# A change to a kernel

A Trainium2 kernel in raw Bass. Each change is traced through the code before it is run; then its result is given, and at the end why.

## The inputs

From the reference program:

~~~python
kernel_name = 'mk_gnn_preln_d4_gnn_r32_7fdc14'
~~~

The reference program's inputs, by name, type and shape:

~~~text
x: float32 [3125, 128]
src: int32 [53125]
dst: int32 [53125]
edge_type_8: int32 [53125]
edge_weight: float32 [53125]
L0_gnn_W1: float32 [128, 128]
L0_gnn_W2: float32 [128, 128]
L0_gnn_a_s: float32 [128]
L0_gnn_a_t: float32 [128]
L1_gnn_weight: float32 [4, 128, 128]
L1_gnn_w_comp: float32 [8, 4]
L1_gnn_root_weight: float32 [128, 128]
L1_gnn_bias: float32 [128]
L2_gnn_W1: float32 [128, 128]
L2_gnn_b1: float32 [128]
L2_gnn_g1: float32 [128]
L2_gnn_be1: float32 [128]
L2_gnn_W2: float32 [128, 128]
L2_gnn_b2: float32 [128]
L2_gnn_g2: float32 [128]
L2_gnn_be2: float32 [128]
L3_gnn_Wq1: float32 [128, 128]
L3_gnn_bq1: float32 [128]
L3_gnn_Wk1: float32 [128, 128]
L3_gnn_bk1: float32 [128]
L3_gnn_Wv1: float32 [128, 128]
L3_gnn_bv1: float32 [128]
L3_gnn_We1: float32 [1, 128]
L3_gnn_Ws1: float32 [128, 128]
L3_gnn_bs1: float32 [128]
L3_gnn_Wq2: float32 [128, 128]
L3_gnn_bq2: float32 [128]
L3_gnn_Wk2: float32 [128, 128]
L3_gnn_bk2: float32 [128]
L3_gnn_Wv2: float32 [128, 128]
L3_gnn_bv2: float32 [128]
L3_gnn_We2: float32 [1, 128]
L3_gnn_Ws2: float32 [128, 128]
L3_gnn_bs2: float32 [128]
~~~

## The kernel

This version passes the check below. Parts that the changes do not touch are left out, as marked.

~~~python
import concourse.bass as bass
from concourse import mybir
from contextlib import ExitStack
class Tally:
    def __init__(self, sem):
        self.sem, self.n, self.at = sem, 0, None
    def enter(self, i, per):
        self.at = (i, per, self.n)
    def leave(self, trips):
        _, per, start = self.at
        self.n, self.at = start + per * trips, None
    def leave_iteration(self):
        assert self.n - self.at[2] == self.at[1], (self.n - self.at[2], self.at[1])
    def step(self, instruction):
        instruction.then_inc(self.sem, 1)
        self.n += 1
        return self.value()
    def value(self):
        return self.n if self.at is None else self.at[0] * self.at[1] + self.n
def gnn_stack_kernel(nc, A, out):
    f32, bf16, i32, u32 = mybir.dt.float32, mybir.dt.bfloat16, mybir.dt.int32, mybir.dt.uint32
    ALU, ACT, AX = mybir.AluOpType, mybir.ActivationFunctionType, mybir.AxisListType
    ds = bass.ds
    N, D = A["x"].shape
    E = A["src"].shape[0]
    P = 128
    TPG, GPC = 4, 8
    TPC = TPG * GPC
    NCH = -(-E // (P * TPC))
    T = NCH * TPC
    EP = T * P
    NB = 2 * -(-(N + P) // (2 * P))
    NP = NB * P
    NBK = -(-N // P)
    NV = NBK * P
# ... lines 36 to 42 stand in the diff
    LRING = 19
    LONE = 12
    BANK, STEP, NBANK = 512, 512 - P, 8
    LAST = (NBANK - 1) * STEP
    TOP = NBANK * STEP
    assert TOP < N <= LAST + BANK <= NV
    HEADS, HD = 4, D // 4
    NREL, NBASE = A["L1_gnn_w_comp"].shape
# ... lines 51 to 59 left out
    NSLOT = 5
    assert NP % NCH == 0 and NCH * TPC * P - E < P and TPC * HEADS == P
    ctx = ExitStack()
    with ctx:
        ctx.enter_context(nc.allow_non_contiguous_dma(reason="columns of a few vectors, and one value for each window"))
        def sb(name, shape, dt=f32):
            return ctx.enter_context(nc.sbuf_tensor(name, shape, dt))
        def sem(name):
            return ctx.enter_context(nc.semaphore(name))
        def dram(name, shape, dt=f32):
# ... lines 70 to 80 left out
        hT = sb("h_transposed", [P, NP])
        numS = sb("sums_transposed", [P, N + SPAN])
        extS = sb("extra_sums_transposed", [8, N + SPAN])
        numT, extT = numS[:, 0:NP], extS[:, 0:NP]
        ring = sb("gathered_rows", [P, RSLOTS[1] * TPG * 2 * D])
        ident = sb("identity", [P, P])
        iota_j = sb("iota_window", [P, P])
        zeros_w = sb("zero_weights", [P, P], bf16)
# ... lines 89 to 95 stand in the diff
        fpen = sb("start_penalty", [P, NCH, P], bf16)
        bpen = sb("end_penalty_reversed", [P, NCH, P], bf16)
        prefF = sb("start_seen_penalty", [P, NCH, P], bf16)
        prefB = sb("end_ahead_penalty", [P, NCH, P], bf16)
        penF_row = sb("tile_penalty_forward", [1, NCH, HEADS, TPC + 1], bf16)
        penB_row = sb("tile_penalty_backward_reversed", [1, NCH, HEADS, TPC], bf16)
# ... lines 102 to 108 stand in the diff
        prod = sb("query_key_products", [P, 2, TPG * D])
        msg = sb("messages", [P, 2, TPG, D])
        STa = sb("window_distance", [P, 2, TPG * P], bf16)
        ST = sb("node_edge_onehot", [P, 2, TPG * P])
        drow_sb = sb("dst_in_window_row", [P, 2, 2 * TPG * P], bf16)
        qwin = sb("query_window", [P, QS, TPG, 132])
# ... lines 115 to 118 left out
        pe8 = sb("edge_factors", [P, 2, 8, TPC])
# ... lines 120 to 122 left out
        M2s = sb("segment_max_backward", [P, P])
# ... lines 124 to 140 left out
        Wr = sb("relation_weights", [P, NREL, D])
        rootW = sb("root_weight", [P, D])
        G1T = sb("gcn_w1_transposed", [P, P])
        G2T = sb("gcn_w2_transposed", [P, P])
# ... lines 145 to 147 left out
        bq = [sb(f"query_key_value_bias_{i}", [P, 388]) for i in range(2)]
        Wsk = [sb(f"skip_weight_{i}", [P, D]) for i in range(2)]
        WeH8 = [sb(f"edge_weight_by_head_{i}", [P, 8]) for i in range(2)]
# ... lines 151 to 161 stand in the diff
        at_ones = LRING * TPG * D
        at_part = RSLOTS[1] * TPG * 2 * D - NP
        at_stage = at_part - 4096
        assert at_ones + (LONE - 8) * TPG * P <= at_part and RSLOTS[0] * TPG * 132 <= RSLOTS[1] * TPG * 2 * D
# ... lines 166 to 170 left out
        more_ones = ring[:, at_ones:at_ones + (LONE - 8) * TPG * P].rearrange("p (g n) -> p g n", n=TPG * P)
        Sl = ([Sb[:, i].rearrange("p t j -> p (t j)") for i in range(SBN)] + [prod[:, i, :] for i in range(2)]
              + [ST[:, i, :] for i in range(2)] + [msg[:, 0].rearrange("p t d -> p (t d)")]
# ... lines 174 to 179 stand in the diff
                           for a, n in ((0, 6), (6, 2), (8, 8)))
        tmpA = msg[:, 1, :, :]
        tmpB = msg[:, 0, :, :]
        basisW = prod[:, 1, :].rearrange("p (b d) -> p b d", d=D)
        wqT = ST[:, 0, 0:2 * P].rearrange("p (q d) -> p q d", d=P)
        blkT = msg[:, 1, 0:2, :]
        iota_i = hrow[:, 0, :].bitcast(i32)
# ... lines 187 to 189 left out
        vbuf = ring[:, 6144:6144 + 2 * NCH * P + T + NG]
        tile_f, span_f = (vbuf[0:1, 2 * NCH * P + a:2 * NCH * P + a + n] for a, n in ((0, T), (T, NG)))
# ... lines 192 to 197 left out
        banks = ctx.enter_context(nc.psum_tensor("banks", [P, NBANK * BANK], f32))
# ... lines 199 to 202 left out
        QXf = [banks[:, BANK * (4 + 2 * i):BANK * (6 + 2 * i)] for i in range(2)]
        QX = [q.rearrange("p (t w) -> p t w", w=256) for q in QXf]
        by_bank = banks[:].rearrange("p (i n) -> p i n", n=BANK)
# ... lines 206 to 219 left out
        S = {n: sem(n) for n in names}
        gathered = [sem(f"gathered{g}") for g in range(max(RSLOTS))]
        lgathered = [sem(f"linear_gathered{g}") for g in range(LRING)]
        qwin_in = [sem(f"qwin_in{g}") for g in range(QS)]
# ... lines 224 to 229 left out
        STORE, TOTAL, OF_BLOCK = [], [], []
        count = [0] * NSLOT
        for n in range(6):
            slots = min(NSLOT, 4096 // (TABW[n] * GROUPS[n][0]))
            b0, groups, of = 0, [], {}
            for gi, m in enumerate(GROUPS[n]):
                slot = gi % slots
# ... lines 237 to 244 left out
        STG = [0, NBK, 2 * NBK, 3 * NBK, 3 * NBK + (NBK + 1) // 2, 4 * NBK + (NBK + 1) // 2]
        CH = [(q, min(q + 512, NV)) for q in range(0, NV, 512)]
        NCHK = len(CH)
        def staged_rows(n, b):
            slot, b0, m, before = STORE[n][OF_BLOCK[n][b]]
# ... lines 250 to 252 left out
        ATT = [dict(k=0, H=1, table=att0_d, width=132, win=q0_d, ww=4, v0=0),
               dict(k=1, H=HEADS, table=kv_d, width=2 * D, win=q_d, ww=132, v0=D),
               dict(k=2, H=HEADS, table=kv_d, width=2 * D, win=q_d, ww=132, v0=D)]
        LIN = [dict(k=0, table=rel_d, idx=relI), dict(k=1, table=gcn_d, idx=srcI), dict(k=2, table=gcn_d, idx=srcI)]
        ORDER = ["att0", "lin0", "lin1", "lin2", "att1", "att2"]
        att_base = lambda a: a["k"] * NG
        last_step = NG + LAG + 2
        def in_slot(s, ring_size):
            return s // ring_size + 1
        def landed(k, s):
            slot = s % RSLOTS[k]
            before = sum(-(-(NG - slot) // RSLOTS[j]) for j in range(k) if slot < RSLOTS[j])
            return 16 * TPG * (before + in_slot(s, RSLOTS[k]))
# ... lines 266 to 271 stand in the diff
            return [engine.snap(r, donate=True, min_val=0, max_val=top) for r in held]
        @block.sync
        def _(sp):
# ... lines 275 to 283 left out
            for name, to in (("src", src_in.bitcast(i32)), ("edge_type_8", type_in.bitcast(i32)), ("edge_weight", ew_in)):
# ... lines 285 to 288 left out
                sp.dma_start(to[rows:rows + 1, NCH - 1, 0:E - full - rows * P],
                             A[name][full + rows * P:E].unsqueeze(0)).then_inc(S["edges_loaded"], 16)
            sp.wait_ge(S["dst_copied"], 16)
            sp.wait_ge(S["pads_stored"], 32)
            for j in range(3):
                v = dpad[j:j + EP].rearrange("(c t p) -> t c p", t=TPC, p=P)
                for h in range(HEADS):
                    sp.dma_start(dst3[j].bitcast(i32)[TPC * h:TPC * h + TPC], v).then_inc(S["dst_loaded"], 16)
            bv = dpad[1:EP + 1].rearrange("(c t p) -> t c p", t=TPC, p=P)
            sp.dma_start(base_col.bitcast(i32), bv[:, :, 0]).then_inc(S["dst_loaded"], 16)
            sp.dma_start(baseI[:], dpad[1:EP + 1].rearrange("(g q) -> g q", q=P)[:, 0].unsqueeze(0)).then_inc(S["dst_loaded"], 16)
            sp.dma_start(nbI[:], dpad[0:EP].rearrange("(c q) -> c q", q=TPC * P)[:, 0].unsqueeze(0)).then_inc(S["dst_loaded"], 16)
# ... lines 301 to 310 left out
            def store_tables(n, parts):
                for slot, b0, m, _ in STORE[n]:
                    if n == 3:
                        sp.wait_ge(S["staged"], STG[3] + (b0 + m + 1) // 2)
                        sp.wait_ge(S["staged_odd"], (b0 + m) // 2)
                    else:
                        sp.wait_ge(S["staged"], STG[n] + b0 + m)
                    at = slot * GROUPS[n][0] * TABW[n]
                    rows = stage[:, at:at + m * TABW[n]].rearrange("p (b w) -> p b w", w=TABW[n])
                    for table, width, off in parts:
                        sp.dma_start(table[b0 * P:(b0 + m) * P, :].rearrange("(b p) d -> p b d", p=P),
                                     rows[:, :, off:off + width]).then_inc(S[f"tstored{slot}"], 16)
            def tables_stored(n):
                for slot in range(NSLOT):
                    sp.wait_ge(S[f"tstored{slot}"], TOTAL[n][slot])
            def attention_inputs(a):
                b, k = att_base(a), a["k"]
                def row_inputs(s):
                    half = s // 2 % 2
                    if s >= 4:
                        sp.wait_ge(S["st_ready"], b + s - 2)
# ... lines 332 to 340 stand in the diff
                    for t in range(TPG):
                        sp.dma_start(qwin[:, s % QS, t, 0:a["ww"]], a["win"][ds(bases[t], P), :]).then_inc(qwin_in[s % QS], 16)
            store_tables(0, [(att0_d, 132, 0), (q0_d, 4, 129)])
            sp.wait_ge(S["stored0"], 16)
            tables_stored(0)
            sp.wait_ge(S["spans_ready"], 1)
# ... lines 347 to 362 left out
        def _(pool):
            own = Tally(S["pool_own"])
            pool.memset(xN[:, FULLB:NB, :], 0.0).then_inc(S["x_zeroed"], 1)
            pool.memset(pads_sb[0:1, 0:1], -1)
            pool.memset(pads_sb[0:1, 1:1 + P], N).then_inc(S["consts_ready"], 1)
# ... lines 368 to 385 left out
            def attention_gathers(n, a):
                for slot in range(NSLOT):
                    pool.wait_ge(S[f"tstored{slot}"], TOTAL[n][slot])
                slots = RSLOTS[a["k"]]
                for s in range(NG):
                    if s >= slots:
                        pool.wait_ge(S["msg_ready"], att_base(a) + s - slots + 1)
# ... lines 393 to 397 left out
            def linear_gathers(n, p):
                for slot in range(NSLOT):
                    pool.wait_ge(S[f"tstored{slot}"], TOTAL[n][slot])
                for k in range(NG):
                    K = NG * p["k"] + k
                    if k >= LRING:
                        pool.wait_ge(S["rows_used"], K - LRING + 1)
                    for t in range(TPG):
# ... lines 406 to 408 left out
                        ).then_inc(lgathered[K % LRING], 16)
            def edge_parts(j):
                pool.wait_ge(S["part_ready"], j + 1)
                for b0, b1 in ((0, 1), (1, 3), (3, 6), (6, 10), (10, 15), (15, 20), (20, NBK)):
# ... lines 413 to 418 left out
                    pool.wait_ge(own.sem, own.value())
                    last = pool.tensor_tensor(part, part, brow[:, 1 + j, :].unsqueeze(1).broadcast_to([P, m, D]), ALU.add)
                    if j == 1:
                        own.step(last)
                        pool.wait_ge(own.sem, own.value())
# ... lines 424 to 428 left out
            pool.wait_ge(S["deg_psum"], 13)
# ... lines 430 to 432 left out
            pool.wait_ge(S["hT_all"], 2 * NCHK)
# ... lines 434 to 443 left out
        def _(act):
            own = Tally(S["act_own"])
            act.wait_ge(S["consts_ready"], 1)
            act.dma_start(dpad[0:1].unsqueeze(0), pads_sb[0:1, 0:1]).then_inc(S["pads_stored"], 16)
            act.dma_start(dpad[E + 1:EP + 2].unsqueeze(0), pads_sb[0:1, 1:EP + 2 - E]).then_inc(S["pads_stored"], 16)
# ... lines 449 to 477 left out
            act.copy(R0[:, 0:D], QXf[1][:, 0:D])
            act.copy(R0[:, D:D + 2], QXf[1][:, 3 * D:3 * D + 2]).then_inc(S["r0_ready"], 1)
            act.copy(G1T[:], QXf[1][:, D:2 * D])
            act.copy(G2T[:], QXf[1][:, 2 * D:3 * D])
            act.copy(wqT.rearrange("p a b -> p (a b)"), QXf[1][:, 512:768]).then_inc(S["wT_used"], 1)
            act.wait_ge(S["wmul_ready"], 1)
            for q in range(2):
                act.mul(Rq[q][:, 2 * D:3 * D], Rq[q][:, 2 * D:3 * D], SC)
                act.mul(Rq[q][:, 3 * D:3 * D + 4], QXf[0][:, 512 + 4 * q:516 + 4 * q], SC)
# ... lines 487 to 492 stand in the diff
                act.activation(rstd[:, s:e], mv[:, s:e, 1], ACT.Sqrt, bias=eps_t[:]).then_inc(S["sqrt_done"], 1)
            def normed(b, m):
                act.wait_ge(S["norm_ready"], NBT * m + next(j for j in range(NBT) if b < BATCH[j][1]) + 1)
                if b >= 2:
                    act.wait_ge(S["hT_psum"], NBK * m + b - 1)
                act.activation(hrow[:, b % 2, :], xN[:, b, :], ACT.Relu, bias=nbias[:, b:b + 1], scale=rstd[:, b:b + 1]
                               ).then_inc(S["h_row"], 1)
            def turned(b, m):
                act.wait_ge(S["hT_psum"], NBK * m + b + 1)
                act.copy(hT[:, b * P:(b + 1) * P], HP[b % 2][:, 0:P]).then_inc(S["hT_block"], 1)
            def stage_table(b, n):
                to, slot, before = staged_rows(n, b)
                act.wait_ge(S["tab_psum"], NBK * n + b + 1)
                act.wait_ge(S[f"tstored{slot}"], before)
                if n == 0:
                    act.copy(to[:, 0:132], QXf[b % 2][:, 0:132]).then_inc(S["tab_kept"], 1)
                elif n == 1:
                    act.copy(to, QXf[b % 2][:, 0:NREL * D]).then_inc(S["staged"], 1)
                else:
                    act.activation(to, QXf[b % 2][:, 0:D], ACT.Copy, scale=dinvN[:, b:b + 1]).then_inc(S["staged"], 1)
# ... lines 513 to 523 left out
            def attention(a):
                k, b, cb, H = a["k"], att_base(a), a["k"] * NCH, a["H"]
                L3 = k > 0
                def targets(s):
                    half = s // 2 % 2
                    if s % 2 == 0:
                        act.wait_ge(S[f"drow_in{half}"], 16 * (k * (NG // 4) + s // 4 + 1))
# ... lines 531 to 537 stand in the diff
                    if L3:
                        g = s % GPC
                        act.wait_ge(S["k_used"], (k - 1) * NG + s + 1)
                        act.copy(qwe[:, s // GPC % 2, :, TPG * g:TPG * (g + 1)].rearrange("p h t -> p t h"),
                                 QX[s % 2][:, :, D:D + HEADS]).then_inc(S["qwe_kept"], 1)
                def exponentials(c):
                    act.wait_ge(S["am_ready"], cb + c + 1)
                    rws = H if L3 else 2
                    act.activation(pe8[:, c % 2, 0:rws, :], am[:, 0:rws, :], ACT.Exp).then_inc(S["p_ready"], 1)
                    act.wait_ge(S["fac_psum"], cb + c + 1)
# ... lines 548 to 563 stand in the diff
            act.activation(dinvN[:, 0:NBK], exN[:, 0:NBK, 2], ACT.Sqrt, bias=1.0).then_inc(S["deg_sqrt"], 1)
            norm_tables(1, 1)
            for j in range(13):
# ... lines 567 to 572 stand in the diff
                act.activation(squares, numT[:, 0:N], ACT.Square, bias=small[:, 2:3], accum_out=small[:, 3:4]
                               ).then_inc(S["gsum_ready"], 1)
                act.wait_ge(S["gsum_psum"], 2 * j + 2)
                act.activation(small[:, 4:5], MTB[:, 1:2], ACT.Sqrt, bias=eps_t[:], scale=1.0 / (N * D)).then_inc(S["gsqrt_done"], 1)
                act.wait_ge(S["gsq_ready"], 2 * j + 2)
# ... lines 578 to 583 stand in the diff
            for q in range(NCHK):
                for b in range(CH[q][0] // P, CH[q][1] // P):
                    if b % 2 == 0:
# ... lines 587 to 592 stand in the diff
            norm_tables(3, 4)
            attention(ATT[1])
            for b in range(NBK):
                turned(b, 4)
            attention(ATT[2])
        @block.vector
        def _(dve):
            d = Tally(S["dve"])
            def then(ins):
                dve.wait_ge(d.sem, d.step(ins))
            def tt(o, x, y, op):
                return dve.tensor_tensor(o, x, y, op)
            dve.wait_ge(S["consts_ready"], 5)
            dve.tensor_copy(iota_j[:], iota_i)
            then(dve.tensor_copy(small[:, 15:16], iota_pi[:]))
            dve.tensor_scalar(neg_iota_p[:], small[:, 15:16], -1.0, None, ALU.mult)
            dve.tensor_scalar(ident[:], iota_j[:], small[:, 15:16], None, ALU.is_equal).then_inc(S["ident_ready"], 1)
            dve.memset(ones_f[:], 1.0)
            then(dve.memset(headmask[:], 0.0))
# ... lines 612 to 618 stand in the diff
            dve.wait_ge(S["weights_in1"], 16 * NWEIGHTS)
            for q in range(2):
                dve.tensor_scalar(hrow[:, q, :], ones_f[:], wecol[:, 2 + q:3 + q], None, ALU.mult)
                dve.tensor_scalar(WeH8[q][:, 4:8], headmask[:], wecol[:, q:q + 1], None, ALU.mult).then_inc(S["we_ready"], 1)
            dve.wait_ge(S["dst_loaded"], NDL)
            i3 = [x.bitcast(i32) for x in dst3]
            dve.tensor_scalar(baseI[:], baseI[:], TOP, None, ALU.min)
            then(dve.tensor_scalar(base_col.bitcast(i32), base_col.bitcast(i32), TOP, None, ALU.min))
            then(tt(dst_rel, i3[1][0:TPC], base_col.bitcast(i32).unsqueeze(2).broadcast_to([TPC, NCH, P]), ALU.subtract))
            dve.tensor_copy(drow_out, dst_rel)
            tt(dst3[0], i3[1], i3[0], ALU.not_equal)
            then(tt(dst3[2], i3[1], i3[2], ALU.not_equal))
            dve.tensor_scalar(nbI[:], nbI[:], 0, None, ALU.max)
            dve.tensor_scalar(cont_row[:], dst3[0][0:1, :, 0], -1.0, 1.0, ALU.mult, ALU.add).then_inc(S["lanes_ready"], 1)
# ... lines 633 to 643 left out
            dve.tensor_copy(tile_offI[:], tile_f).then_inc(S["spans_ready"], 1)
# ... lines 645 to 649 left out
            dve.tensor_copy(startP[:], NU[1][:, 0:T]).then_inc(S["idx_ready"], 2)
# ... lines 651 to 664 left out
            dve.tensor_scalar(R0[:, 131:132], R0[:, 130:131], 0.2, None, ALU.mult).then_inc(S["r0_ready"], 1)
# ... lines 666 to 679 left out
            def turned(b, m, n):
                dve.wait_ge(S["hT_psum"], NBK * m + b + 1)
                if n == 0:
# ... lines 683 to 686 left out
                    dve.tensor_copy(blkT[:, b % 2, :], HP[b % 2][:, 0:P]).then_inc(S["hT_block"], 1)
                else:
                    dve.tensor_copy(hT[:, b * P:(b + 1) * P], HP[b % 2][:, 0:P]).then_inc(S["hT_block"], 1)
            def kept_rows(b):
                to, slot, before = staged_rows(0, b)
                dve.wait_ge(S["tab_kept"], b + 1)
                dve.tensor_copy(wx[:, b, :], QXf[b % 2][:, 0:D])
                tt(to[:, 132:133], to[:, 130:131], to[:, 131:132], ALU.max).then_inc(S["staged"], 1)
            def stage_table(b, n):
                to, slot, before = staged_rows(n, b)
                dve.wait_ge(S["tab_psum"], NBK * n + b + 1)
                dve.wait_ge(S[f"tstored{slot}"], before)
                if n == 3:
                    dve.tensor_scalar(to, QXf[b % 2][:, 0:D], dinvN[:, b:b + 1], None, ALU.mult).then_inc(S["staged_odd"], 1)
                else:
                    tt(to, QXf[b % 2][:, 0:388], bq[n - 4][:], ALU.add).then_inc(S["staged"], 1)
            def new_rows(b, f):
# ... lines 704 to 711 left out
                elif f == 1:
                    tt(tmpA[:, b % 2, :], o, brow[:, 0, :], ALU.add).then_inc(S["fin_used"], 1)
                    dve.wait_ge(S["fin_used"], NBK + b + 1)
                    then(dve.scalar_tensor_tensor(xb, tmpA[:, b % 2, :], 0.0, xb, ALU.max, ALU.add))
                else:
                    tt(xb, o, xb, ALU.add).then_inc(S["fin_used"], 1)
# ... lines 718 to 737 left out
            def attention(a):
                k, b, cb, H = a["k"], att_base(a), a["k"] * NCH, a["H"]
                L3 = k > 0
                LN = P
                kb = (k - 1) * NG
                ex = 8 if L3 else 3
                for slot in range(NSLOT):
                    dve.wait_ge(S[f"tstored{slot}"], TOTAL[(0, 4, 5)[k]][slot])
# ... lines 746 to 750 left out
                def products(s):
                    dve.wait_ge(S["expand_done"], b + s + 1)
                    dve.wait_ge(gathered[s % RSLOTS[k]], landed(k, s))
                    tt(prod[:, s % 2, :].rearrange("p (t w) -> p t w", w=D), QX[s % 2][:, :, 0:D],
                       rows_of(a, s)[:, :, 0:D], ALU.mult).then_inc(S["k_used"], 1)
                def head_sums(s):
                    g = s % GPC
                    dve.wait_ge(S["k_used"], kb + s + 1)
# ... lines 759 to 761 left out
                def add_sums(s):
# ... lines 763 to 766 left out
                    if s % GPC == 0:
                        dve.wait_ge(S["rescaled"], cb + s // GPC + 1)
                    elif not L3 or s + LAG >= NG:
                        dve.wait_ge(S["ex_used"], b + s)
                    tt(numS[:, w], numS[:, w], NU[s % 2][:], ALU.add).then_inc(S["nu_used"], 1)
                    dve.wait_ge(S["ex_ready"], b + s + 1)
                    tt(extS[0:ex, w], extS[0:ex, w], MTB[0:ex, 0:SPAN], ALU.add).then_inc(S["ex_used"], 1)
                def messages(s):
# ... lines 775 to 784 stand in the diff
                    if L3:
                        dve.wait_ge(S["qwe_kept"], kb + GPC * c + GPC)
                        then(tt(am[:], qwe[:, c % 2], ewP[:, c * TPC:(c + 1) * TPC].unsqueeze(1).broadcast_to([P, HEADS, TPC]), ALU.mult))
                        tt(alpha[:], am[:], alphax[:], ALU.add).then_inc(S["alpha_ready"], 1)
                    else:
                        dve.wait_ge(S["expand_done"], b + GPC * c + GPC)
                        for g in range(GPC):
                            dve.wait_ge(gathered[(GPC * c + g) % RSLOTS[k]], landed(k, GPC * c + g))
                        qx = self_scores(c)
                        at = GPC * c % RSLOTS[k] * TPG
# ... lines 795 to 797 left out
                        tt(alphax[:, 0, :], alpha[:, 0, :], qx[:, :, 3], ALU.max).then_inc(S["alpha_ready"], 1)
# ... lines 799 to 816 left out
                def segment_maxima(c):
# ... lines 818 to 820 left out
                    tt(Ms[0:LN, :], Ms[0:LN, :], M2s[0:LN, :], ALU.max).then_inc(S["M_ready"], 1)
                def below_maxima(c):
# ... lines 823 to 835 left out
                    dve.tensor_scalar((delta_ext3 if L3 else delta_ext0)[:, 0:2 * H].rearrange("p (a h) -> p a h", h=H), dl,
                                      cont_row[:, c:c + 1], None, ALU.mult).then_inc(S["delta_ready"], 1)
# ... lines 838 to 845 left out
                def rescale(c):
                    shared, = load_values(dve, nbI[0:1, c:c + 1], f"shared_{k}_{c}", 1, N)
                    dve.wait_ge(S["fac_ready"], cb + c + 1)
                    if c:
                        dve.wait_ge(S["ex_used"], b + GPC * c)
                    w = ds(shared, 1)
                    dve.tensor_scalar(numT[:, w], numT[:, w], facs[:, 0:1], None, ALU.mult)
                    dve.tensor_scalar(extT[0:ex, w], extT[0:ex, w], facs[0:ex, 1:2], None, ALU.mult).then_inc(S["rescaled"], 1)
                FIRST = {0: scores, 1: row_scans, 2: below_maxima}
                SECOND = {0: tile_scans, 1: segment_maxima, 2: factors, LAG - GPC: rescale}
                for s in range(last_step):
                    c, r = divmod(s - GPC, GPC)
                    if L3 and 0 <= s - 1 < NG:
                        head_sums(s - 1)
                    if 0 <= s - 1 - LAG < NG:
                        add_sums(s - 1 - LAG)
                    if L3 and s < NG:
# ... lines 863 to 865 left out
                    if 0 <= s + 1 - LAG < NG:
                        messages(s + 1 - LAG)
                    if r in SECOND and 0 <= c < NCH:
                        SECOND[r](c)
# ... lines 870 to 895 stand in the diff
            def relation_sums():
                dve.tensor_copy(numT[:, 0:TOP].rearrange("p (i n) -> p i n", n=STEP), by_bank[:, :, 0:STEP])
                then(dve.tensor_copy(numT[:, TOP:NV], by_bank[:, NBANK - 1, STEP:BANK]))
                over = numT[:, STEP:TOP].rearrange("p (i n) -> p i n", n=STEP)[:, :, 0:P]
                tt(over, over, by_bank[:, 0:NBANK - 1, STEP:BANK], ALU.add).then_inc(S["numT_ready"], 1)
            def graph_conv_sums(j):
                real = N - TOP
                dve.scalar_tensor_tensor(numT[:, 0:TOP].rearrange("p (i n) -> p i n", n=STEP), by_bank[:, :, 0:STEP], 1.0,
                                         dinvT[:, 0:TOP].rearrange("p (i n) -> p i n", n=STEP), ALU.mult, ALU.mult,
                                         accum_out=small[:, 8:9])
                dve.scalar_tensor_tensor(tails, by_bank[:, 0:NBANK - 1, STEP:BANK], 1.0,
                                         dinvT[:, STEP:TOP].rearrange("p (i n) -> p i n", n=STEP)[:, :, 0:P], ALU.mult, ALU.mult,
                                         accum_out=small[:, 9:10])
                dve.scalar_tensor_tensor(numT[:, TOP:N], by_bank[:, NBANK - 1, STEP:STEP + real], 1.0, dinvT[:, TOP:N],
                                         ALU.mult, ALU.mult, accum_out=small[:, 10:11])
                then(tt(numT[:, N:NV], by_bank[:, NBANK - 1, STEP + real:BANK], dinvT[:, N:NV], ALU.mult))
                over = numT[:, STEP:TOP].rearrange("p (i n) -> p i n", n=STEP)[:, :, 0:P]
                tt(over, over, tails, ALU.add)
                dve.tensor_reduce(small[:, 0:1], small[:, 8:11], AX.X, ALU.add).then_inc(S["gsum_ready"], 1)
            def extras():
                dve.wait_ge(S["ext_psum"], EXT[0] + 1)
                EXT[0] += 1
                then(dve.tensor_copy(exN[:, 0:NBK, :].rearrange("p b e -> p (b e)"), MID[:, 0:8 * NBK]))
# ... lines 919 to 929 stand in the diff
            then(dve.reciprocal(exN2[:, 0:NBK, 3], exN2[:, 0:NBK, 2]))
# ... lines 931 to 936 stand in the diff
            def graph_layer(j):
                for q in range(NCHK):
                    if j == 0:
                        dve.wait_ge(S["hT_block"], 2 * NBK + CH[q][1] // P)
# ... lines 941 to 943 left out
                    tt(numS[:, w], hT[:, w], dinvT[:, w], ALU.mult).then_inc(S["scaled_ready"], 1)
                linear(LIN[1 + j])
# ... lines 946 to 951 left out
                dve.scalar_tensor_tensor(small[:, 2:3], MTB[:, 0:1], -1.0 / (N * D), bc, ALU.mult, ALU.add).then_inc(S["gsq_ready"], 1)
# ... lines 953 to 962 left out
            def scaled_rows(b, j):
# ... lines 964 to 969 left out
                tt(tmpB[:, b % 4, :], QXf[b % 2][:, 512:512 + D], edge_part[:, b, :], ALU.add).then_inc(S["fin_used"], 1)
            def summed_rows(b, j):
                dve.wait_ge(S["fin_used"], (3 + j) * NBK + b + 1)
                if j == 0:
                    if b >= 2:
                        dve.wait_ge(S["hT_psum"], 4 * NBK + b - 1)
                    tt(hrow[:, b % 2, :], tmpA[:, b % 4, :], tmpB[:, b % 4, :], ALU.add).then_inc(S["h_row"], 1)
                else:
                    tt(xN[:, b, :], tmpA[:, b % 4, :], tmpB[:, b % 4, :], ALU.add).then_inc(S["xo_ready"], 1)
            for j in range(2):
                attention(ATT[1 + j])
                dve.memset(done_mark[:], 0.0).then_inc(S["numT_ready"], 1)
# ... lines 982 to 984 left out
                tt(exN2[:, 0:NBK, 0:4], exN[:, 0:NBK, 4:8], exN2[:, 0:NBK, 4:8], ALU.mult).then_inc(S["part_ready"], 1)
# ... lines 986 to 993 left out
        def _(pe):
            I = ident
            def mm(o, l, r, start=True, stop=True):
                return pe.matmul(o, l, r, start=start, stop=stop)
# ... lines 998 to 1026 left out
            def turn(b, m):
                pe.wait_ge(S["h_row"], NBK * m + b + 1)
                if b >= 2:
                    pe.wait_ge(S["hT_block"], NBK * m + b - 1)
                pe.transpose(HP[b % 2][:, 0:P], hrow[:, b % 2, :], I[:]).then_inc(S["hT_psum"], 1)
            def table_block(b, m, n):
                k = b % 2
                if n == 3:
                    pe.wait_ge(S["hT_all"], b * P // 512 + 1)
                    if b >= 2:
                        pe.wait_ge(S["staged_odd"] if k else S["staged"], b // 2 + (0 if k else STG[3]))
                else:
                    pe.wait_ge(S["hT_block"], NBK * m + b + 1)
                    if b >= 2:
                        pe.wait_ge(S["staged"], STG[n] + b - 1)
# ... lines 1042 to 1048 left out
                elif n in (2, 3):
                    last = mm(QXf[k][:, 0:D], h, (G1T, G2T)[n - 2][:])
                else:
                    last = mm(QXf[k][:, 0:388], h, Rq[n - 4][:])
                last.then_inc(S["tab_psum"], 1)
            def finish_block(b, f):
# ... lines 1055 to 1057 left out
                if f == 2:
                    pe.wait_ge(S["hT_all"], NCHK + b * P // 512 + 1)
                if b >= 2:
# ... lines 1061 to 1073 stand in the diff
                    if f is not None and i < NBK:
                        finish_block(i, f)
                    if i - 1 in AT:
# ... lines 1077 to 1079 left out
            pe.wait_ge(S["spans_ready"], 1)
            def offsets(s, name):
                return [0] + load_values(pe, tile_offI[0:1, TPG * s:TPG * s + TPG], f"{name}_{s}", TPG, SPAN - P)[1:]
            def clear(bank, rows):
                mm(bank[0:rows, 0:SPAN], zeros_w[:, 0:rows],
                   fpen[:, 0:TPG, :].rearrange("q c p -> q (c p)"), True, False)
            def attention(a):
                k, b, cb = a["k"], att_base(a), a["k"] * NCH
                L3 = k > 0
                ex = 8 if L3 else 3
                kb = (k - 1) * NG
                sb0 = SBASE[k]
                def expand(s):
                    c, g = divmod(s, GPC)
                    pe.wait_ge(S["st_ready"], b + s + 1)
# ... lines 1095 to 1106 stand in the diff
                    x = (alpha if L3 else alphax)[:].rearrange("p h t -> p (h t)")
                    pe.transpose(MID[:, 0:P], x, I[:]).then_inc(S["xT_ready"], 1)
                def tile_ends(c):
                    pe.wait_ge(S["scans_ready"], cb + c + 1)
                    mm(MID[0:1, P:2 * P], Fs[:, P - 1:P], I[:])
                    mm(MID[0:1, 2 * P:3 * P], Bs[:, 0:1], I[:]).then_inc(S["rows_ready"], 1)
                def tile_starts(c):
                    pe.wait_ge(S["rowscan_ready"], cb + c + 1)
                    mm(MID[:, 384:385], before_row[:], ones_row[:, 0:1])
                    mm(MID[:, 385:386], after_row[:], ones_row[:, 0:1]).then_inc(S["cols_ready"], 1)
                def turn_maxima(c):
                    pe.wait_ge(S["M_ready"], cb + c + 1)
                    pe.transpose(MID[:, 0:P], Ms[:], I[:]).then_inc(S["MT_ready"], 1)
                def spread_changes(c):
                    pe.wait_ge(S["delta_ready"], cb + c + 1)
                    mm(MID[:, 386:387], delta_feat[:], ones_row[:, 0:1])
                    mm(MID[0:ex, 387:388], (delta_ext3 if L3 else delta_ext0)[:, 0:ex], ones_row[:, 0:1]
                       ).then_inc(S["fac_psum"], 1)
# ... lines 1125 to 1130 stand in the diff
                        last = mm(NU[s % 2][:, ds(off[t], P)], msg[:, s % 2, t, :], Sb[:, s % SBN, t, :], False, t == TPG - 1)
                    last.then_inc(S["nu_ready"], 1)
                    if s:
                        pe.wait_ge(S["ex_used"], b + s)
                    clear(MTB, 8)
                    for t in range(TPG):
                        last = mm(MTB[0:ex, ds(off[t], P)], pe8[:, c % 2, 0:ex, TPG * g + t], Sb[:, s % SBN, t, :], False, t == TPG - 1)
                    last.then_inc(S["ex_ready"], 1)
                HOPS = {0: (turn_scores, tile_ends), 1: (tile_starts, turn_maxima), 2: (spread_changes,)}
                for s in range(-1, last_step):
                    if 0 <= s + 1 < NG:
                        expand(s + 1)
                    if 0 <= s - LAG < NG:
                        node_sums(s - LAG)
                    c, r = divmod(s - GPC, GPC)
                    if r in HOPS and 0 <= c < NCH:
                        for hop in HOPS[r]:
                            hop(c)
            def open_banks(p):
                k = p["k"]
# ... lines 1151 to 1172 stand in the diff
                    pe.wait_ge(S["s_ready"], SBASE[3 + p["k"]] + k + 1)
                    pe.wait_ge(lgathered[K % LRING], 16 * TPG * (K // LRING + 1))
                    for t in range(TPG):
                        last = mm(banks[:, ds(at[t], P)], lrows[:, TPG * (K % LRING) + t, :], Sl[k % LONE][:, t, :],
                                  False, False)
                    if k == NG - 1:
                        for i in range(NBANK):
                            last = mm(by_bank[:, i, 0:1], zeros_w[:], fpen[:, 0, 0:1], False, True)
                    last.then_inc(S["rows_used"], 1)
            def transposes_of_extras(j):
                pe.wait_ge(S["numT_ready"], (1, 3, 4)[j])
                for b in range(NBK):
                    last = pe.transpose(MID[:, 8 * b:8 * b + 8], extT[:, b * P:(b + 1) * P], I[0:8, 0:8])
                last.then_inc(S["ext_psum"], 1)
            def graph_sums(j):
                pe.wait_ge(S["gsum_done"], j + 1)
                mm(MTB[:, 0:1], ones_f[:], small[:, 1:2]).then_inc(S["gsum_psum"], 1)
                pe.wait_ge(S["gsum_ready"], 2 * j + 2)
                mm(MTB[:, 1:2], ones_f[:], small[:, 3:4]).then_inc(S["gsum_psum"], 1)
            norm_tables(None, 0, 0)
            attention(ATT[0])
            transposes_of_extras(0)
            norm_tables(0, 1, 1)
# ... lines 1196 to 1202 stand in the diff
            graph_sums(0)
            for b in range(NBK):
                table_block(b, None, 3)
            linear(LIN[2])
# ... lines 1207 to 1228 left out
    for name, value in inputs.items():
# ... lines 1230 to 1236 left out
~~~

## The check

Each version is built for the chip and then run in the instruction-level simulator with its race detector on. The run must end, and the outputs must be finite and agree with the reference within bounds. A version can fail by a data race, a semaphore race, a deadlock, NaN or inf, wrong values, a read of memory that it has not written, or a refusal by the build. The simulator fills memory that was never written with NaN and refuses most reads of bytes that still belong to an earlier tile. The race detector takes semaphore waits and drains, with what follows from them, as order. Queue order serves between TensorE's matmuls and transposes, except in the row-tile case below; on another engine it does not order a compute instruction's write after an earlier compute instruction's read, whatever the distance. It also counts as data races, when nothing orders them, two engines on one PSUM bank and 32-partition quadrant, reads included; two matmuls from different row tiles of one tiling mode into one bank and quadrant; and two Pool instructions in which different Q7 cores both read or both write the same 16 partitions, the cores being counted from each operand's start partition. A wait on an engine's compute instruction covers its earlier compute instructions. Most reads of SBUF or PSUM bytes last written under another tensor's name are refused, padding included.

## Change 1, to the kernel above

~~~diff
--- before.py
+++ after.py
@@ -36,7 +36,8 @@
     NG = NCH * GPC
     SPAN = TPG * P
     assert TPG == 4 and NG % 4 == 0
-    QS = 2
+    QS = 4
+    TS = 4
     RSLOTS = [24, 15, 15]
     LAG = 12
     SBN = 3
@@ -89,7 +90,7 @@
         neg_iota_p = sb("minus_partition", [P, 1])
         ones_row = sb("ones_row", [1, P])
         dstP = sb("dst_in_window_by_edge", [P, T])
-        startP = sb("segment_start_by_edge", [P, T])
+        startP = sb("segment_start_by_edge", [P, T], bf16)
         ewP = sb("edge_weight_by_edge", [P, T])
         srcI = sb("src_index", [P, T], i32)
         relI = sb("src_relation_index", [P, T], i32)
@@ -102,7 +103,6 @@
         cont_row = sb("chunk_continues", [1, NCH])
         baseI = sb("window_base", [1, NCH * TPC], i32)
         span_baseI = sb("group_span_base", [1, NG], i32)
-        tile_bankI = sb("tile_place_in_banks", [1, T], i32)
         tile_offI = sb("tile_offsets_in_span", [1, T], i32)
         nbI = sb("shared_node", [1, NCH], i32)
         Sb = sb("edge_node_onehot", [P, SBN, TPG, P])
@@ -151,11 +151,11 @@
         WeB = [sb(f"edge_weight_row_{i}", [P, D]) for i in range(2)]
         wecol = sb("edge_weight_columns", [P, 4])
         small = sb("gcn_small", [P, 16])
-        pads_sb = sb("pads", [1, 1 + P], i32)
+        pads_sb = Sb[0:1, 0].rearrange("p t j -> p (t j)")[:, 0:1 + P].bitcast(i32)
         iota_pi = sb("partition_int", [P, 1], i32)
         ones_f = sb("ones", [P, P])
         headmask = sb("head_mask", [P, HEADS])
-        sel_deg = sb("degree_row_selector", [8, P])
+        sel_deg = M2s[0:8, :]
         done_mark = sb("done_mark", [1, 1])
         sbrow = sb("tile_backward_row", [1, P])
         wcomp = sb("relation_coefficients", [P, NREL * NBASE])
@@ -174,6 +174,7 @@
               + [more_ones[:, i, :] for i in range(LONE - 8)])
         Sl = [x.rearrange("p (t j) -> p t j", j=P) for x in Sl]
         tails = prod[:].rearrange("p a n -> p (a n)")[:, 0:(NBANK - 1) * P].rearrange("p (i n) -> p i n", n=P)
+        tile_bankI = pe8[0:1].rearrange("p k a t -> p (k a t)")[:, 0:T].bitcast(i32)
         W1nat, W2nat, g1nat, g2nat = (prod[:, 0, m * D:(m + 1) * D] for m in range(4))
         node_work = STa[:].rearrange("p k n -> p (k n)").bitcast(f32)
         stats, mv, exN2 = (node_work[:, NB * a:NB * (a + n)].rearrange("p (b n) -> p b n", n=n)
@@ -266,6 +267,11 @@
         def rows_of(a, s):
             rows = ring[:, 0:RSLOTS[a["k"]] * TPG * a["width"]].rearrange("p (t w) -> p t w", w=a["width"])
             return rows[:, TPG * (s % RSLOTS[a["k"]]):TPG * (s % RSLOTS[a["k"]]) + TPG, :]
+        def onehot_of(k, s):
+            if s % TS < 2:
+                return ST[:, s % TS, :]
+            more = prod[:] if k == 0 else Wr[:].rearrange("p (a r) d -> p a (r d)", a=2)
+            return more[:, s % TS - 2, :]
         def load_values(engine, at, name, n, top):
             held = [engine.alloc_register(f"{name}_{t}") for t in range(n)]
             engine.load(held, at)
@@ -332,9 +338,10 @@
                     sp.dma_start(drow_sb[:, half, :], drow[s * TPG * P:(s + 2) * TPG * P].unsqueeze(0).broadcast_to([P, 2 * TPG * P])
                                  ).then_inc(S[f"drow_in{half}"], 16)
                 row_inputs(0)
+                row_inputs(2)
                 for s in range(NG):
-                    if s % 2 == 0 and s + 2 < NG:
-                        row_inputs(s + 2)
+                    if s % 2 == 0 and s + 4 < NG:
+                        row_inputs(s + 4)
                     bases = load_values(sp, baseI[0:1, TPG * s:TPG * s + TPG], f"base_{k}_{s}", TPG, N)
                     if s >= QS:
                         sp.wait_ge(S["expand_done"], b + s - QS + 1)
@@ -487,6 +494,12 @@
                 act.mul(bq[q][:, 2 * D:3 * D], bq[q][:, 2 * D:3 * D], SC)
                 act.mul(bq[q][:, 3 * D:3 * D + 4], QXf[0][:, 520 + 4 * q:524 + 4 * q], SC)
             act.copy(facs[:], neg_iota_p[:].broadcast_to([P, 2])).then_inc(S["wprep_done"], 1)
+            def edge_onehots(to, s):
+                for t in range(TPG):
+                    last = act.activation(to[:, t, :], iota_j[:], ACT.Square, bias=dstP[:, TPG * s + t:TPG * s + t + 1], scale=-1.0)
+                own.step(last)
+                act.wait_ge(own.sem, own.value())
+                act.activation(to, to, ACT.Relu, bias=1.0, scale=-1.0).then_inc(S["s_ready"], 1)
             def deviations(m, j):
                 s, e = BATCH[j]
                 act.wait_ge(S["stats_ready"], NBT * m + j + 1)
@@ -531,7 +544,7 @@
                     q = s % 2 * TPG * P
                     own.step(act.activation(STa[:, s % 2, :], drow_sb[:, half, q:q + TPG * P], ACT.Square, bias=neg_iota_p[:]))
                     act.wait_ge(own.sem, own.value())
-                    act.activation(ST[:, s % 2, :], STa[:, s % 2, :], ACT.Relu, bias=1.0, scale=-1.0
+                    act.activation(onehot_of(k, s), STa[:, s % 2, :], ACT.Relu, bias=1.0, scale=-1.0
                                    ).then_inc(S["st_ready"], 1)
                 def edge_terms(s):
                     act.wait_ge(S["expand_done"], b + s + 1)
@@ -548,16 +561,29 @@
                     act.activation(facs[:, 0:1], MID[:, 386:387], ACT.Exp)
                     ex = 8 if L3 else 3
                     act.activation(facs[0:ex, 1:2], MID[0:ex, 387:388], ACT.Exp).then_inc(S["fac_ready"], 1)
-                for s in range(2):
+                for s in range(TS):
                     targets(s)
-                for s in range(NG + 3):
+                for s in range(NG + LAG - 2):
                     if s < NG:
                         edge_terms(s)
-                    if s + 2 < NG:
-                        targets(s + 2)
+                    u = s + 2 - LAG
+                    if 0 <= u < NG:
+                        if u >= SBN:
+                            act.wait_ge(S["ex_ready"], b + u - SBN + 1)
+                        edge_onehots(Sb[:, u % SBN], u)
+                    if s + TS < NG:
+                        targets(s + TS)
                     c, r = divmod(s - GPC, GPC)
                     if r == 2 and 0 <= c < NCH:
                         exponentials(c)
+            def linear(p):
+                for k in range(NG):
+                    if k == 8:
+                        for slot in range(NSLOT):
+                            act.wait_ge(S[f"tstored{slot}"], TOTAL[1 + p["k"]][slot])
+                    if k >= LONE:
+                        act.wait_ge(S["rows_used"], NG * p["k"] + k - LONE + 1)
+                    edge_onehots(Sl[k % LONE], k)
             norm_tables(0, 0)
             attention(ATT[0])
             act.wait_ge(S["deg_ready"], 1)
@@ -567,6 +593,7 @@
                 act.wait_ge(S["deg_psum"], j + 1)
                 act.activation(dinvT[:, j * 256:(j + 1) * 256], QXf[j % 2][:, 0:256], ACT.Sqrt, bias=1.0
                                ).then_inc(S["deg_sqrt"], 1)
+            linear(LIN[0])
             norm_tables(2, 2)
             def graph_norm(j):
                 act.wait_ge(S["gsq_ready"], 2 * j + 1)
@@ -578,6 +605,7 @@
             def graph_rows(q):
                 w = slice(*CH[q])
                 act.activation(hT[:, w], numT[:, w], ACT.Relu, bias=small[:, 7:8], scale=small[:, 6:7]).then_inc(S["hT_all"], 1)
+            linear(LIN[1])
             graph_norm(0)
             for q in range(2):
                 graph_rows(q)
@@ -587,6 +615,7 @@
                         stage_table(b, 3)
                 if q + 2 < NCHK:
                     graph_rows(q + 2)
+            linear(LIN[2])
             graph_norm(1)
             for q in range(NCHK):
                 graph_rows(q)
@@ -612,7 +641,6 @@
             for h in range(HEADS):
                 last = dve.memset(headmask[HD * h:HD * (h + 1), h:h + 1], 1.0)
             then(last)
-            then(dve.tensor_copy(sel_deg[:], ident[0:8, 2:3].broadcast_to([8, P])))
             dve.wait_ge(S["edges_loaded"], 16 * 9)
             dve.tensor_copy(src_in, src_in.bitcast(i32)).then_inc(S["src_ready"], 1)
             dve.tensor_copy(type_in, type_in.bitcast(i32)).then_inc(S["src_ready"], 1)
@@ -775,10 +803,13 @@
                     g = s % GPC
                     v = rows_of(a, s)[:, :, a["v0"]:a["v0"] + D].rearrange("p t (h d) -> p t h d", h=H)
                     f = pe8[:, s // GPC % 2, 0:H, TPG * g:TPG * g + TPG].rearrange("p h t -> p t h").unsqueeze(3).broadcast_to([P, TPG, H, D // H])
-                    tt(msg[:, s % 2].rearrange("p t (h d) -> p t h d", h=H), v, f, ALU.mult).then_inc(S["msg_ready"], 1)
-                    tt(Sb[:, s % SBN], iota_j[:].unsqueeze(1).broadcast_to([P, TPG, P]),
-                       dstP[:, TPG * s:TPG * s + TPG].unsqueeze(2).broadcast_to([P, TPG, P]),
-                       ALU.is_equal).then_inc(S["s_ready"], 1)
+                    if L3:
+                        last = tt(msg[:, s % 2].rearrange("p t (h d) -> p t h d", h=H), v, f, ALU.mult)
+                    else:
+                        for t in range(TPG):
+                            last = dve.tensor_scalar(msg[:, s % 2, t, :], v[:, t, 0, :],
+                                                     pe8[:, s // GPC % 2, 0, TPG * g + t:TPG * g + t + 1], None, ALU.mult)
+                    last.then_inc(S["msg_ready"], 1)
                 def self_scores(c):
                     return QXf[c % 2][:, 0:4 * TPC].rearrange("p (t w) -> p t w", w=4)
                 def scores(c):
@@ -870,26 +901,17 @@
                 dve.wait_ge(S["ex_used"], b + NG)
             def bank_places():
                 step = prod[0:1, 0, 0:T].bitcast(i32)
-                then(dve.tensor_copy(tile_bankI[:], baseI[:]))
+                then(dve.tensor_copy(tile_bankI, baseI[:]))
                 for i in range(1, NBANK):
                     then(dve.tensor_scalar(step, baseI[:], i * STEP, P, ALU.is_ge, ALU.mult))
-                    last = tt(tile_bankI[:], tile_bankI[:], step, ALU.add)
+                    last = tt(tile_bankI, tile_bankI, step, ALU.add)
                     if i < NBANK - 1:
                         then(last)
                 last.then_inc(S["spans_ready"], 1)
             def linear(p):
-                for slot in range(NSLOT):
-                    dve.wait_ge(S[f"tstored{slot}"], TOTAL[1 + p["k"]][slot])
-                for k in range(NG):
-                    K = NG * p["k"] + k
-                    if k >= LONE:
-                        dve.wait_ge(S["rows_used"], K - LONE + 1)
-                    tt(Sl[k % LONE], iota_j[:].unsqueeze(1).broadcast_to([P, TPG, P]),
-                       dstP[:, TPG * k:TPG * k + TPG].unsqueeze(2).broadcast_to([P, TPG, P]),
-                       ALU.is_equal).then_inc(S["s_ready"], 1)
-                    if p["k"] == 0 and k % GPC == GPC - 1:
-                        c = k // GPC
-                        dve.wait_ge(S["deg_sqrt"], 14)
+                if p["k"] == 0:
+                    dve.wait_ge(S["deg_sqrt"], 14)
+                    for c in range(NCH):
                         piece = dinvT[:, c * (NP // NCH):(c + 1) * (NP // NCH)]
                         dve.reciprocal(piece, piece)
                 dve.wait_ge(S["rows_used"], NG * (p["k"] + 1))
@@ -919,11 +941,10 @@
             EXT = [0]
             dve.wait_ge(S["x_loaded"], 32)
             norm_tables(None, 0, 0)
-            bank_places()
             attention(ATT[0])
             dve.memset(done_mark[:], 0.0).then_inc(S["numT_ready"], 1)
             extras()
-            dve.memset(done_mark[:], 0.0).then_inc(S["deg_ready"], 1)
+            dve.tensor_copy(sel_deg, ident[0:8, 2:3].broadcast_to([8, P])).then_inc(S["deg_ready"], 1)
             then(dve.tensor_scalar(exN2[:, 0:NBK, 0], exN[:, 0:NBK, 0], 0.0, None, ALU.is_equal))
             then(tt(exN2[:, 0:NBK, 1], exN[:, 0:NBK, 1], exN2[:, 0:NBK, 0], ALU.add))
             then(tt(exN2[:, 0:NBK, 2], exN[:, 0:NBK, 0], exN2[:, 0:NBK, 1], ALU.add))
@@ -931,6 +952,7 @@
             dve.wait_ge(S["deg_sqrt"], 1)
             then(dve.reciprocal(dinvN[:, 0:NBK], dinvN[:, 0:NBK]))
             norm_tables(0, 1, 1)
+            bank_places()
             linear(LIN[0])
             relation_sums()
             norm_tables(1, 2, 2)
@@ -1061,13 +1083,9 @@
                     pe.wait_ge(S["fin_used"], NBK * f + b - 1)
                 w = slice(b * P, (b + 1) * P)
                 o = NU[b % 2][:, 0:P]
-                if f == 1:
-                    mm(o, numT[:, w], I[:], stop=False)
-                    last = mm(o, hT[:, w], rootW[:], start=False)
-                else:
-                    last = pe.transpose(o, hT[:, w] if f == 2 else numT[:, w], I[:])
-                    if f > 2:
-                        last = mm(QXf[b % 2][:, 512:512 + D], hT[:, w], Wsk[f - 3][:])
+                last = pe.transpose(o, hT[:, w] if f == 2 else numT[:, w], I[:])
+                if f > 2:
+                    last = mm(QXf[b % 2][:, 512:512 + D], hT[:, w], Wsk[f - 3][:])
                 last.then_inc(S["fin_psum"], 1)
             def norm_tables(f, m, n):
                 for i in range(STEPS):
@@ -1095,12 +1113,12 @@
                     pe.wait_ge(qwin_in[s % QS], 16 * TPG * (k * (NG // QS) + in_slot(s, QS)))
                     if L3:
                         if s >= 2:
-                            pe.wait_ge(S["k_used"], kb + s - 1)
+                            pe.wait_ge(S["qwe_kept"], kb + s - 1)
                     elif g == 0 and c >= 2:
                         pe.wait_ge(S["am_ready"], cb + c - 1)
                     for t in range(TPG):
                         to = QX[s % 2][:, t, 0:132] if L3 else QXf[c % 2][:, 4 * (TPG * g + t):4 * (TPG * g + t) + 4]
-                        last = mm(to, ST[:, s % 2, t * P:(t + 1) * P], qwin[:, s % QS, t, 0:a["ww"]])
+                        last = mm(to, onehot_of(k, s)[:, t * P:(t + 1) * P], qwin[:, s % QS, t, 0:a["ww"]])
                     last.then_inc(S["expand_done"], 1)
                 def turn_scores(c):
                     pe.wait_ge(S["alpha_ready"], cb + c + 1)
@@ -1125,6 +1143,7 @@
                 def node_sums(s):
                     c, g = divmod(s, GPC)
                     off = offsets(s, f"off_{k}")
+                    pe.wait_ge(S["msg_ready"], b + s + 1)
                     pe.wait_ge(S["s_ready"], sb0 + s + 1)
                     clear(NU[s % 2], P)
                     for t in range(TPG):
@@ -1151,22 +1170,22 @@
                 pe.wait_ge(S["fin_used"], NBK * min(k + 1, 2))
                 if k == 0:
                     pe.wait_ge(S["deg_sqrt"], 14)
-                    pe.wait_ge(S["spans_ready"], 2)
-                    for i in range(NBANK):
-                        clear(by_bank[:, i, :], P)
-                    return
-                pe.wait_ge(S["staged"], STG[2 + k])
-                if k == 2:
-                    pe.wait_ge(S["staged_odd"], NBK // 2)
-                pe.wait_ge(S["scaled_ready"], NCHK * k)
+                    pe.wait_ge(S["hT_block"], 2 * NBK)
+                else:
+                    pe.wait_ge(S["staged"], STG[2 + k])
+                    if k == 2:
+                        pe.wait_ge(S["staged_odd"], NBK // 2)
+                    pe.wait_ge(S["scaled_ready"], NCHK * k)
                 for i in range(NBANK):
                     own = BANK if i == NBANK - 1 else STEP
-                    mm(by_bank[:, i, 0:own], (G1T, G2T)[k - 1][:], numT[:, STEP * i:STEP * i + own], True, False)
+                    mm(by_bank[:, i, 0:own], (rootW, G1T, G2T)[k][:], (hT if k == 0 else numT)[:, STEP * i:STEP * i + own], True, False)
                     if own < BANK:
                         mm(by_bank[:, i, own:BANK], zeros_w[:], fpen[:, 0, :], False, False)
             def linear(p):
                 for k in range(NG):
                     K = NG * p["k"] + k
+                    if k == 0 and p["k"] == 0:
+                        pe.wait_ge(S["spans_ready"], 2)
                     at = load_values(pe, tile_bankI[0:1, TPG * k:TPG * k + TPG], f"place_{K}", TPG, NBANK * BANK - P)
                     if k == 0:
                         open_banks(p)
@@ -1196,7 +1215,7 @@
             pe.wait_ge(S["staged"], STG[2])
             for q in range(13):
                 pe.wait_ge(S["deg_sqrt"], max(q, 1))
-                mm(QXf[q % 2][:, 0:256], sel_deg[:], extT[:, 256 * q:256 * q + 256]).then_inc(S["deg_psum"], 1)
+                mm(QXf[q % 2][:, 0:256], sel_deg, extT[:, 256 * q:256 * q + 256]).then_inc(S["deg_psum"], 1)
             linear(LIN[0])
             norm_tables(1, 2, 2)
             linear(LIN[1])
~~~

### Trace

1. The diff in order.
- QS goes 2 to 4 and TS=4 is new: `qwin` has four slots.
- `startP` becomes bf16.
- The `tile_bankI` tensor is dropped.
- `pads_sb` becomes a view of `Sb`, and `sel_deg` a view of `M2s`.
- `tile_bankI` becomes a view of `pe8` partition 0.
- `onehot_of` puts slots 2 and 3 in `prod` (k=0) or `Wr` (k>0).
- SP prefetches `drow` four steps ahead.
- ACT gains `edge_onehots`, a longer attention loop and `linear(p)` three times.
- DVE loses the one-hots in `messages` and `linear`. `messages` uses tensor_scalar for k=0.
- `bank_places()` moves after `norm_tables(0, 1, 1)`, and `sel_deg` is written with `deg_ready`.
- PE: the root term moves into `open_banks(0)`, expand waits `qwe_kept`, node_sums waits `msg_ready`, and the `spans_ready` wait moves.

2. Sizes. TOP = 8*384 = 3072 and LAST+BANK = 3200, so NBK = 25, NV = 3200, NB = 26, NP = 3328. NP divides by NCH; the 13 `dinvT` pieces and the 13-column-block loops fit NCH = 13, giving NG = 104 and T = 416. `pe8` holds 2*8*32 = 512 words per partition, so `[:, 0:T]` fits. SBUF grows by 4224 B (`qwin`) and shrinks by 1664+832+516+512 = 3524 B, net +700 B; the total cannot be formed because declarations are left out.

3. `pads_sb`. Pool writes word 0 and words 1..128 of `Sb` row 0. ACT's two DMAs follow `consts_ready`, and the second reads at most words 1..128 because EP-E < 128. Does a later `Sb` write overtake them? SP waits `pads_stored` 32 before the `dst3` loads. DVE waits `dst_loaded`, and its later `norm_ready` reaches ACT before ACT's first edge one-hot. Closed on the printed lines; whether a left-out setup view uses `Sb` is not visible.

4. `sel_deg`. DVE copies `ident[0:8, 2:3]` into `M2s[0:8]` and increments `deg_ready`. ACT waits `deg_ready` 1 before its first `deg_sqrt`, and PE waits `deg_sqrt` at least 1 before `mm(..., sel_deg, ...)`. The last `M2s` read increments `M_ready`; PE waits for that and DVE later waits on PE's results, so the overwrite is ordered.

5. `startP` in bf16. It is copied from `NU[1]`. Its readers are left out; a 0/1 flag is exact in bf16. No fault shown.

6. `drow` and `qwin`. `row_inputs(s+4)` waits `st_ready` b+s+2, so targets s and s+1, the readers of that half, are done. At s=0 the value is b+2, reached without SP's further help. `qwin` at s=4 waits `expand_done` b+1, the reader of slot 0. The arrival count k*(104//4)+s//4+1 is whole. Closed.

7. Node one-hots. `targets(s+4)` follows `edge_terms(s)`, which waits `expand_done` b+s+1; expand(s) read slot s%4. For s=0, targets(4) writes ST slot 0 after expand(0); at s=99, targets(103) writes slot 3 after expand(99). `STa[s%2]`: the own wait after Square(s-1) covers Relu(s-2), so the rewrite is ordered. For k=0 slots 2 and 3 are `prod`, last used in setup, ahead of `norm_ready`. For k>0 `Wr` gives two rows of 512 with NREL = 8, and its matmul reads ended before the `tab_psum` waits of table 1.

8. Edge one-hots in attention. Four Squares compute (dst - iota)^2, `own.step(last)` and its wait cover them, and Relu(1-x) gives 0/1. u = s-10, so s=10 gives u=0 and s=113 gives u=103, all 104. u=3 at s=13 waits `ex_ready` b+1. Can that deadlock? PE node_sums(0) comes at iteration 12 after expand(13), which needs `st_ready` 14 (targets run to 16) and `qwe_kept` 12 (edge_terms(11) is done). Exponentials for chunk 0 run at s=10. No cycle. All `s_ready` increments now come from ACT in ORDER's sequence.

9. PE. `open_banks(0)` starts every bank with rootW and hT over `own` columns under start=True, and zero-weights matmuls cover the overlap columns. `hT_block` 2*NBK says `hT` is complete. `finish_block(f=1)` then transposes sums that already contain the root term. Values stay consistent.

10. `tile_bankI`. DVE writes `pe8` after attention 0 is over and increments `spans_ready`; PE waits for 2 before the first load. `pe8` is next rewritten in attention 1, after `rows_used` of the last linear. Closed.

11. The moved `bank_places`. Its scratch is `step = prod[0:1, 0, 0:T].bitcast(i32)`, written seven times by `tensor_scalar(step, baseI[:], i * STEP, P, ...)` and read seven times by the add. It now runs on DVE after `norm_tables(0, 1, 1)`. What does ACT do in that interval? After the thirteen `deg_sqrt` steps it enters `linear(LIN[0])`. Sl is Sb0, Sb1, Sb2, prod0, prod1, ST0, ST1, msg0, then four `more_ones`, so Sl[3] is `prod[:, 0, :]`.

12. ACT's waits before k=3. k=0,1,2 and 3 meet neither `if k == 8` nor `if k >= LONE`; the only wait is on ACT's own semaphore. At k=3, t=0..3 Squares write `prod[:, 0, 0:512]` on all partitions, including partition 0 words 0..415, and the Relu rewrites them. Could an earlier ACT wait imply that bank_places ended? `deg_psum` 13 comes from PE, behind `staged` STG[2] = 50 and ACT's own `deg_sqrt`; the table stages rely on DVE work inside norm_tables(0,1,1), which precedes `bank_places`. Nothing there follows the moved call. Its completion signal is `spans_ready` 2, and ACT does not wait for it.

13. The reverse direction: does DVE wait for ACT's k=3 before bank_places? `dve.wait_ge(S["deg_sqrt"], 14)` sits in DVE's `linear`, after bank_places, and would cover only instructions ahead of ACT's linear. Separate engines are independent unless a semaphore joins them, as the Trainium skill's Architecture page states. The old DVE `linear` ran behind bank_places, with its waits, on one engine; moving the one-hots to ACT removed that relation.

14. Other early linear slots. `more_ones` overlaps `stage`, and the k=8 wait on `tstored` covers it. In LIN[2], `tails` reads of `prod` precede `gsq_ready`, which ACT waits for. Slot reuse at k>=12 waits `rows_used`. These hold.

15. Weighing. The pair DVE `step` and ACT Sl[3], both on `prod[0:1, 0, 0:416]`, is unordered on every schedule. Altered bank places or one-hots would be possible consequences, but the missing order itself meets the race detector first. No build refusal or cycle was found on the printed lines. The forecast is a data race on `prod` at the start of the first linear pass.

Verdict before the run: it fails with a data race (chance of passing: 5 in 100).

### Result

The version failed with a data race.

~~~text
RaceCondition: Single-core race (core 0)
WRITE(query_key_products) without proper synchronization with prior op READ(query_key_products) which is DVE instruction #1319, but this WRITE is only synchronized with DVE instructions through #1304.
Prior Instruction I-25750 : DVE ADD32_U16LIMBS wait:S[dve]>=191 out=[dt.uint16@edge_factors_set:[[1024, 1], [1, 832]]] in=[dt.uint16@edge_factors_set:[[1024, 1], [1, 832]], dt.uint16@query_key_products_set:[[2048, 1], [1, 832]], 0, 0] isa_opcode=174 verify=True op_name=ADD32_U16LIMBS rd1_en=True subdim=8 shape=CustomDveShape.TTSS imm2=16 row=1 perf_max=1 stateful=False  update:S[spans_ready]++1
Current Instruction I-17267 : ACT Activation out=[dt.float32@query_key_products_set:[[1024, 128], [1, 128]]] in=[dt.float32@iota_window_set:[[128, 128], [1, 128]], dt.float32@dst_in_window_by_edge_set+12:[[416, 128], [1, 1]], -1, 0] func=ActivationFunctionType.Square 
~~~

## Trying a fix

Steps 11 to 13 found this: DVE #1319 is the last of the fifteen bank_places instructions after #1304, reading step in `prod`; ACT's Square is Sl[3], its bias at dstP + 12 = TPG * 3. Before k == 3 of the first linear pass, ACT needs `spans_ready` 2.

~~~diff
--- before.py
+++ after.py
@@ -584,4 +584,6 @@
                     if k >= LONE:
                         act.wait_ge(S["rows_used"], NG * p["k"] + k - LONE + 1)
+                    if p["k"] == 0 and k == 3:
+                        act.wait_ge(S["spans_ready"], 2)
                     edge_onehots(Sl[k % LONE], k)
             norm_tables(0, 0)
~~~

The second `spans_ready` increment is on bank_places' last add, so the wait covers every earlier use of step. DVE reaches it once table 1's work is done, needing nothing from ACT's linear, so no cycle forms. Later passes meet `prod` behind `norm_ready` and `gsq_ready`. No bytes are added. The risk is a hidden fault in code not yet checked: the root term in the banks, LIN[1], LIN[2], or the `Wr` one-hots in attentions 1 and 2. Chance of passing: 82 in 100.

The patched version passed the check.

The run confirms the missing order and that the wait closes no cycle; nothing was run on a chip. The patch cures the fault: ACT's k = 3 now follows the last use of `step`. It gives up the overlap of `bank_places` with ACT's one-hots from k = 3 on in the first pass. Calling `bank_places()` between DVE's `extras()` and the `deg_ready` increment, which ACT already awaits, would likely serve too, untried.

## Why change 1 failed

The deciding rule is that engines are joined only by semaphores (the Trainium skill's Architecture page). Before the change, `bank_places()` ran ahead of attention 0, and DVE itself wrote the one-hots later, behind its `then` waits. A chip is exposed too: an ACT write between DVE's write and read of `step` would spoil a tile's bank place (not run).

The trace in hindsight. The forecast was right. Steps 11 to 13 decided it, and they hold. Recounted: 13 chunks, 416 tiles, u = 0 to 103, net growth 700 B. Step 5 guessed that `startP` holds a 0/1 flag, and steps 3 and 7 rested partly on left-out setup lines. The patched version keeps those edits and passes, which settles these doubts for the check, as it does the space sum left open in step 2. The trace named no second fault, and the passing run showed none.

To carry over. When work moves from one engine to another, list every alias of its destination buffers and check each scratch use that the old engine's program order, together with its waits, kept apart, especially if that scratch code moves in the same change.
